# A change to a kernel

A Trainium2 kernel in raw Bass. Each change is traced through the code before it is run; then its result is given, and at the end why.

## The inputs

From the reference program:

~~~python
kernel_name = 'mk_cond_seq_d4_seqx_r4_6dd6c8'
~~~

The reference program's inputs, by name, type and shape:

~~~text
x: float32 [8, 256, 288]
cond_1152: float32 [8, 288]
L0_cond_w_adaln: float32 [288, 1728]
L0_cond_b_adaln: float32 [1728]
L0_cond_w_qkv: float32 [288, 864]
L0_cond_b_qkv: float32 [864]
L0_cond_w_proj: float32 [288, 288]
L0_cond_b_proj: float32 [288]
L0_cond_w_gate: float32 [288, 4]
L0_cond_w1: float32 [4, 288, 1152]
L0_cond_b1: float32 [4, 1152]
L0_cond_w2: float32 [4, 1152, 288]
L0_cond_b2: float32 [4, 288]
L1_cond_qkv_w: float32 [288, 864]
L1_cond_qkv_b: float32 [864]
L1_cond_proj_w: float32 [288, 288]
L1_cond_proj_b: float32 [288]
L1_cond_fc1_w: float32 [288, 1152]
L1_cond_fc1_b: float32 [1152]
L1_cond_fc2_w: float32 [1152, 288]
L1_cond_fc2_b: float32 [288]
L1_cond_ada_w: float32 [288, 1728]
L1_cond_ada_b: float32 [1728]
L2_cond_W_qkv: float32 [288, 864]
L2_cond_b_qkv: float32 [864]
L2_cond_W_proj: float32 [288, 288]
L2_cond_b_proj: float32 [288]
L2_cond_W_fc1: float32 [288, 1152]
L2_cond_b_fc1: float32 [1152]
L2_cond_W_fc2: float32 [1152, 288]
L2_cond_b_fc2: float32 [288]
L2_cond_W_ada: float32 [288, 1728]
L2_cond_b_ada: float32 [1728]
L3_cond_P: float32 [288, 64]
L3_cond_W: float32 [2016, 288]
L3_cond_b: float32 [2016]
~~~

## The kernel

This version passes the check below. Parts that the changes do not touch are left out, as marked.

~~~python
from collections import deque
from contextlib import ExitStack
import numpy as np
import concourse.bass as bass
from concourse import mybir
F32 = mybir.dt.float32
F16 = mybir.dt.float16
ALU = mybir.AluOpType
ACT = mybir.ActivationFunctionType
AX = mybir.AxisListType
B, T, C, NH, HD, HID, NE = 8, 256, 288, 16, 18, 1152, 4
NT = B * T // 128
WS = 64.0
QS = float(HD) ** -0.5
EPS = 1e-6
D = 64
NSQ = 12
AR = 12800
PRODUCTS = [(0, 0), (1, 1), (2, 2), (3, 0), (4, 1), (0, 3), (1, 4)]
LAT, FILL, TAB = 0.08, 0.15, 1.3
# ... lines 21 to 30 stand in the diff
    if isinstance(x, list):
        for y in x:
            yield from flat(y)
    else:
        yield x
class Step(dict):
    def __init__(self, kind, sem, first, value, fields):
        super().__init__(fields)
        self.kind, self.sem, self.first, self.value, self.end = kind, sem, first, value, 0.0
    def at(self, k):
        return (self.sem, self.first + k)
def ends(x):
    return max((s.end for s in flat(x)), default=0.0)
class Lane:
    def __init__(self, name):
        self.name, self.steps, self.clock = name, [], 0.0
class Wire:
    def __init__(self):
        self.clock = 0.0
    def land(self, kb, issue):
        self.clock = max(self.clock, issue + 0.2) + kb / 270
        return max(self.clock + 1.6, issue + 2.1)
class Ring:
    def __init__(self, items):
        self.items, self.free = items, [[] for _ in items]
    def take(self):
        i = min((i for i, f in enumerate(self.free) if f is not None), key=lambda i: ends(self.free[i]))
        last, self.free[i] = self.free[i], None
        return i, self.items[i], last
    def held(self):
        return all(f is None for f in self.free)
class Waits:
    def __init__(self, engine):
        self.engine, self.seen = engine, {}
    def wait_ge(self, *events):
        top = {}
        for x in flat(list(events)):
            sem, value = x if isinstance(x, tuple) else (x.sem, x.value)
            if self.seen.get(id(sem), 0) < value and (id(sem) not in top or top[id(sem)][1] < value):
                top[id(sem)] = (sem, value)
        for sem, value in top.values():
            self.seen[id(sem)] = value
            self.engine.wait_ge(sem, value)
def chain(*parts):
    for p in parts:
        yield from p
def slots(ring, n):
    asked = -1.0
    while True:
        free = sorted((f for f in ring.free if f is not None), key=ends)
        if len(free) < n:
            yield "wait"
        elif ends(free[n - 1]) <= asked or not free[n - 1]:
            return
        else:
            asked = ends(free[n - 1])
            yield list(free[n - 1])
def slot(ring):
    return slots(ring, 1)
# ... lines 90 to 104 stand in the diff
            mine = None
            for qu in some:
                if qu and all(x.end is not None for x in qu[0].deps):
                    begin = max(lane.clock, max((x.end for x in qu[0].deps), default=0.0) + LAT)
                    key = (begin if begin > lane.clock + NEAR else lane.clock, qu[0].index)
                    if mine is None or key < mine[0]:
                        mine = key, begin, qu
            if mine and (best is None or mine[1] < best[0]):
                best = mine[1], lane, mine[2]
        if best is None:
            return
        begin, lane, qu = best
        st = qu.popleft()
        if st.kind in TABLES and TABLES[st.kind] != table:
            table, begin = TABLES[st.kind], begin + TAB
        lane.clock = begin + st.cost
        st.end = lands(st, lane.clock)
        lane.steps.append(st)
def part(g, n):
    for _ in range(n):
        v = next(g, "end")
        if v == "end":
            return
        yield v
def run(g):
    for _ in g:
        pass
def program(nc, I, out, scr_ada, scr_v, scr_o, scr_w1, scr_w2):
    ctx = ExitStack()
    with ctx:
        def sb(name, shape, dt=F32):
            return ctx.enter_context(nc.sbuf_tensor(name, shape, dt))
        sems, counts = {}, {}
        def sem(name):
            if name not in sems:
                sems[name] = ctx.enter_context(nc.semaphore("s_" + name))
                counts[name] = 0
            return sems[name]
        wire = Wire()
# ... lines 144 to 150 stand in the diff
            st = Step(kind, s, counts[name], counts[name] + incs, fields)
            counts[name] += incs
            lane.clock = max(lane.clock, max((ends(v) for v in fields.values() if isinstance(v, (Step, list))), default=0.0) + LAT) + cost
# ... lines 154 to 159 stand in the diff
        def sooner(before, *choices):
            at = ends(before)
            return min(choices, key=lambda x: max(x[0].clock, at) + x[1])
        def mm_cost(n, cols, wide=1):
            return n * max(0.058, cols / 2230 * wide + 0.001)
        table = [None]
        def tables(kind):
            if table[0] != kind:
                table[0] = kind
                act.clock += TAB
        X = sb("X", [128, NT, C])
        XT = sb("XT", [128, 5, NT * 128], F16)
        W1 = sb("W1", [128, 5, HID], F16)
        W2 = sb("W2", [128, 19, C], F16)
        WQ = sb("WQ", [128, 5, 3 * C], F16)
        WP = sb("WP", [128, 5, C], F16)
        WG = sb("WG", [128, 5, NE], F16)
        STG = [sb(f"STG{i}", [128, 1152]) for i in range(3)]
        G1 = sb("G1", [128, 2, C])
        SC = sb("SC", [128, 3, 6, 3, B])
        FULL = [sb(f"FULL{i}", [128, 3, 256]) for i in range(2)]
        G2 = sb("G2", [128, 2, C])
        H = sb("H", [128, 2, 9, 2, 256], F16)
        ARENA = sb("ARENA", [128, AR], F16)
        QT = [sb(f"QT{i}", [128, 8, 256], F16) for i in range(2)]
        KT = [sb(f"KT{i}", [128, 8, 256], F16) for i in range(2)]
        V32 = [sb(f"V32_{i}", [128, 2, NH, 32]) for i in range(2)]
        QB = [sb(f"QB{i}", [128, NH, 64], F16) for i in range(2)]
        KB = [sb(f"KB{i}", [128, NH, 64], F16) for i in range(2)]
        SAME = sb("SAME", [128, 8], F16)
        WP1 = sb("WP1", [128, 4, C])
        G32 = [sb(f"G32_{i}", [128, 512]) for i in range(2)]
        TM = [sb(f"TM{i}", [128, C]) for i in range(2)]
        ONES = sb("ONES", [128, 128], F16)
        CT = sb("CT", [96, 3, B])
        CS = sb("CS", [96, 3, 32])
        PLUS = sb("PLUS", [96, 2])
        OSM = sb("OSM", [96, 2 * C])
        OS = [OSM[:, i * C:(i + 1) * C] for i in range(2)]
        IDF = sb("IDF", [128, 128])
        IDH = sb("IDH", [128, 128], F16)
        ID2 = sb("ID2", [128, D])
        STS = [sb(f"ST{w}", [128, 2, 6]) for w in range(2)]
        MVS = [sb(f"MV{w}", [128, 2, 2]) for w in range(2)]
        RSS = [sb(f"RS{w}", [128, 2, 2]) for w in range(2)]
        NMS = [sb(f"NMS{w}", [128, 2]) for w in range(2)]
        PH = sb("PH", [128, 2])
        NM = sb("NM", [128, 2, 2, 8], F16)
        MT = sb("MT", [32, 256], F16)
        DN = sb("DN", [128, 2, NH])
        LG = sb("LG", [128, NT, NE])
        CWA = sb("CW", [128, NT, NE])
        CWM = sb("CWM", [128, 4, NE])
        EV4 = sb("EV4", [128, 36])
        LT = sb("LT", [128, 4, 16])
        LM = sb("LM", [128, 4, 16])
        TRI = sb("TRI", [128, 16])
        L1 = sb("L1", [128, 4])
        EX = sb("EX", [128, 4, 2, D])
        EY = sb("EY", [128, 4, 2, D])
        EW = sb("EW", [128, 4, 2, D])
        AT = sb("AT", [D, C])
        TI = sb("TI", [D, D])
        NMK = sb("NMK", [D, D])
        HS = sb("HS", [D, 8])
        N2 = sb("N2", [D, 3])
        NB = sb("NB", [D, D])
        UT = sb("UT", [128, C])
        WU = sb("WU", [128, 5, D], F16)
        OT = sb("OT", [128, 4, 256])
        HP = sb("HP", [D, 1])
        HQS = sb("HQS", [D, 3 * C])
        HQ, SQ, BC = (HQS[:, k * C:(k + 1) * C] for k in range(3))
        NN = OSM[0:D, 0:4 * D].rearrange("p (a b) -> p a b", b=D)
        NP = OSM[0:D, 4 * D:6 * D].rearrange("p (a b) -> p a b", b=D)
        VR = OSM[0:96, 6 * D:9 * D].rearrange("p (k n) -> p k n", k=3)
        MGE = sb("MGE", [D, D])
        MLT = sb("MLT", [D, D])
        arena = ARENA[:, :]
        used = [0]
        def over(shape, dt=F32):
            n = int(np.prod(shape)) * (2 if dt == F32 else 1)
            a = arena[:, used[0]:used[0] + n]
            used[0] += n
            if dt == F32:
                a = a.bitcast(F32)
            if len(shape) == 2:
                a = a.rearrange("p (a b) -> p a b", b=shape[1])
            elif len(shape) == 3:
                a = a.rearrange("p (a b c) -> p a b c", b=shape[1], c=shape[2])
            return a
        E32 = [over([4, 512]) for _ in range(2)]
        V1 = over([2, C])
        YL = [over([2, C]) for _ in range(2)]
        YO = over([2, C])
        assert used[0] == AR, used[0]
        E1 = [E32[i // 2][:, 2 * (i % 2):2 * (i % 2) + 2, :] for i in range(4)]
        QF, KF = ([z[u][:, :, :].rearrange("p a b -> p (a b)") for u in range(2)] for z in (QT, KT))
        VF = [V32[u][:, :, :, :].rearrange("p a b c -> p (a b) c") for u in range(2)]
        Z = [STG[i][0:D, 0:256] for i in range(3)]
        MB = [STG[i][0:D, 256:256 + C] for i in range(3)]
        OUT = [STG[i][:, 544:544 + 2 * C].rearrange("p (a c) -> p a c", c=C) for i in range(3)]
        STG += [H[:, :, :, :, :].rearrange("p v a b c -> p (v a b c)")[:, 2304 * i:2304 * i + 2304].bitcast(F32) for i in range(4)]
        P = [ctx.enter_context(nc.psum_tensor(f"P{i}", [128, 512], F32))[:, :] for i in range(8)]
        rP = Ring(range(8))
        rYL = [Ring([0]), Ring([1])]
        rE, rE1, rTM, rF, rG, rOS, rSTG = Ring([0, 1]), Ring(range(4)), Ring([0, 1]), Ring([0, 1]), Ring([0, 1]), Ring([0, 1]), Ring(range(7))
        XW = [[] for _ in range(NT)]
        XR = [[] for _ in range(NT)]
        TW = [[] for _ in range(NT)]
        TR = [[] for _ in range(NT)]
        consts = do(pool, "consts", 3.2, incs=1)
        zeros = do(dve, "zeros", 0.4)
        xt_ones = do(pool, "xt_ones", 5.5, incs=7)
        dconsts = do(dve, "dconsts", 4.4, after=consts)
        c_in = do(sp, "c_in", 0.1, incs=16)
        def x_load(lane, b):
            if b < B and not XW[2 * b]:
                XW[2 * b] = XW[2 * b + 1] = [do(lane, "x_in", 0.45, incs=16, raises=f"x_in{b}", b=b)]
        x_load(act, 0)
        silu = do(act, "silu", 0.5, src=c_in, zero=zeros)
        tok = {}
        cond_done = []
        def cond_rows(w, bias, n, dst, plus, name, wide, L=None):
            w_v = w.rearrange("(k p) n -> p k n", p=96)
            stores, total = [], n // C
            for k in range(0, total, wide):
                some = range(min(wide, total - k))
                yield from slots(rSTG, len(some))
                held = [rSTG.take() for _ in some]
                bufs = tuple(i for i, _, _ in held)
                ld = [do(sp, "cond_in", 0.5 + 1.1 * (g == 0), raises=f"stg{i}", incs=16 + 16 * len(some) * (g == 0), bufs=bufs, g=g,
                         w=w_v[:, :, (k + g) * C:(k + g + 1) * C], bias=tuple(bias[(k + x) * C:(k + x + 1) * C] for x in some), free=free) for g, (i, _, free) in enumerate(held)]
                yield
                yield from slot(rP)
                _, j, pf = rP.take()
                m = do(pe, "cond_mm", 0.95, bufs=bufs, j=j, src=ld, silu=silu, free=pf)
                yield [m]
                o, _, of = rOS.take()
                a = do(dve, "cond_add", 0.45, bufs=bufs, j=j, o=o, plus=plus(k, len(some)), mm=m, src=ld, free=of)
                rP.free[j] = [a]
                for i in bufs:
                    rSTG.free[i] = [m, a]
                yield [a]
                last = []
                some = [g for g in some if L is None or k + g in (2, 5)]
                if some:
                    last.append(do(sp, "cond_out", 0.1, raises=f"os{o}", incs=16 * len(some), o=o, gs=tuple(some), dst=tuple(dst[:, (k + g) * C:(k + g + 1) * C] for g in some), src=a))
                    stores = [x for x in stores if x.sem is not last[0].sem] + last
                if L is not None:
                    yield from slot(rP)
                    _, j, pf = rP.take()
                    m = do(pe, "cond_T", 0.4, o=o, n=32 * len(bufs), j=j, src=a, free=pf)
                    rOS.free[o] = last + [m]
                    yield [m]
                    c = do(act, "cond_cols", 0.65, L=L, k=k, n=len(bufs), j=j, src=m)
                    rP.free[j] = [c]
                    for g in range(len(bufs)):
                        tok["cols", L, k + g] = c
                else:
                    rOS.free[o] = last
                for g in some:
                    tok[name, k + g] = list(stores)
                yield
            cond_done.append(stores)
        def split_cols(dst, before, w, cols, scales, bias, eager=False):
            done, loads = [], []
            def load(blk):
                yield from slot(rSTG)
                i, _, free = rSTG.take()
                n = 1 if blk < 2 else 3 + (bias is not None)
                loads.append((i, do(sp, "w_in", 0.45 if blk < 2 else 1.85, raises=f"stg{i}", incs=16 * n, i=i, blk=blk, w=w, cols=cols, bias=bias, free=free)))
            for blk in range(3):
                for x in range(3) if eager and blk == 0 else () if eager else (blk,):
                    yield from load(x)
                yield
                i, ld = loads[blk]
                fin = []
                for a, b, s in scales:
                    if blk < 2:
                        x = do(act, "w_hi", 0.15 + (b - a) * 0.00085, dst=dst, blk=blk, a=a, b=b, scale=s, i=i, src=ld, free=before)
                        y = do(dve, "w_lo", 0.1 + (b - a) * 0.0011, dst=dst, blk=blk, a=a, b=b, scale=s, i=i, src=ld, hi=x, free=before)
                        fin += [x, y]
                    else:
                        x = do(act, "w_hi3", 0.15 + (b - a) * 0.00085, dst=dst, rows=96 if bias is None else 128, a=a, b=b, scale=s, i=i, src=ld, free=before)
                        y = do(dve, "w_lo3", 0.1 + (b - a) * 0.0011, dst=dst, rows=32 if bias is None else 64, a=a, b=b, scale=s, i=i, src=ld, hi=x)
                        fin += [x, y]
                        if bias is not None:
                            x = do(act, "w_bias", 0.15 + (b - a) * 0.00085, dst=dst, a=a, b=b, scale=s, i=i, src=ld, lo=y)
                            fin += [x, y]
                if blk == 2 and bias is None:
                    fin.append(do(dve, "w_zero", 0.45, dst=dst, cols=cols, free=before))
                rSTG.free[i] = fin
                done += fin
                yield
            tok["split"] = done
        LW = [dict(q=("L0_w_qkv", "L0_b_qkv"), p=("L0_w_proj", "L0_b_proj"), a=("L0_w_adaln", "L0_b_adaln"), act=ACT.Gelu_apprx_tanh),
# ... lines 357 to 368 left out
        def wp_load(L):
            w, b = LW[L]["p"]
            if L == 1:
                tok["wp", L] = [do(sp, "wp1_in", 0.1, incs=80, w=I[w], bias=I[b], zero=xt_ones)]
# ... lines 373 to 430 left out
        def copy(kind, c_act, c_dve, **fields):
            lane, c = sooner([v for v in fields.values() if isinstance(v, (Step, list))], (act, c_act), (dve, c_dve))
            return do(lane, kind, c, raises=f"{kind}_{lane.name}", **fields)
        def to_columns(b, y, full):
# ... lines 435 to 444 left out
            for t in (2 * b, 2 * b + 1):
                TW[t], TR[t] = [xt_ones, hi, lo], []
            tok["read"] = [m]
            yield
        def layernorm(w, L, b, sc, sh, mixed=False):
            i, _, free = rYL[w].take()
            aggr = []
            for n in range(2):
                t = 2 * b + n
                s = do(dve, "ln_stats", 0.45, w=w, n=n, t=t, x=XW[t], free=tok.get(("st", w)))
                aggr.append(do(dve, "ln_aggr", 0.13, w=w, n=n, src=s, free=tok.get(("mv", w))))
            tok["st", w] = list(aggr)
            p = do(pool, "ln_eps", 0.74, w=w, src=aggr, free=tok.get(("mv", w)))
# ... lines 458 to 476 left out
            f = copy("full", 1.42 + BIAS, 1.42, L=L, b=b, sc=sc, sh=sh, mixed=mixed, i=i, js=(j, j2), src=m, cols=cols, free=ff)
            rP.free[j], rP.free[j2] = [f], [f]
            yield [f]
            hi = copy("m_hi", 0.9 + BIAS, 0.68, b=b, i=i, src=f, free=before)
            yield [hi]
            lane, cost = sooner([hi], (pool, 3.0), (dve, 1.6))
            lo = do(lane, "m_lo", cost, raises=f"m_lo_{lane.name}", incs=3 if lane is pool else 1, b=b, i=i, src=hi, free=before)
            rF.free[i] = [lo]
            for t in (2 * b, 2 * b + 1):
                TW[t], TR[t] = [xt_ones, hi, lo], []
            yield
        def prep_tokens(b, u, wr_v, full_q, full_k):
# ... lines 489 to 492 left out
            def turned(g, name, full, last, free):
# ... lines 494 to 499 left out
                v = copy("tq" if name == "q" else "tk", 0.97 + BIAS, 1.14, u=u, g=g, j=j, src=m, free=free)
                rP.free[j] = [v]
                made[name].append(v)
# ... lines 503 to 509 left out
        def maxima_tokens(b):
# ... lines 511 to 513 left out
            def maxima(first):
                for c in range(first, 4, 2):
# ... lines 516 to 520 left out
                    for n, jj in enumerate((j, j2)):
                        v = do(dve, "t_top", 0.62, c=c, n=n, j=jj, src=m, free=nm_rd[0])
                        rP.free[jj] = [v]
                        mx.append(v)
# ... lines 525 to 542 left out
        def prep(L, b):
# ... lines 544 to 561 left out
            def values(n):
# ... lines 563 to 566 left out
                if L == 1:
                    a = copy("tv", 0.42 + BIAS, 0.45, n=n, j=j, src=m, free=v1_rd[0])
                else:
                    a = copy("v", 0.42 + BIAS, 0.45, u=u, n=n, j=j, src=m, free=v32_rd[u])
                rP.free[j] = [a]
                wr_v.append(a)
                yield
            def heads(n, s, name, full, last, made):
# ... lines 575 to 582 left out
                full.append([a, d])
# ... lines 584 to 590 left out
                m = do(pe, "qk_T", mm_cost(8, 128), name=name, n=n, j=j, src=[a, d], free=pf, ind=tok.get("ind"))
                last[n] = [m]
                yield [m]
                v = copy("qt" if name == "q" else "kt", 0.93 + BIAS, 0.62, u=u, n=n, j=j, src=m, free=(qt_rd if name == "q" else kt_rd)[u])
                rP.free[j] = [v]
                made.append(v)
# ... lines 597 to 608 left out
        def maxima_rows(L, b):
# ... lines 610 to 613 left out
            def maxima(first):
                for c in range(first, 8, 2):
# ... lines 616 to 620 left out
                    for par, jj in enumerate((j, j2)):
                        v = do(dve, "top", 0.62, c=c, par=par, j=jj, src=m, free=nm_rd[0])
                        rP.free[jj] = [v]
                        mx.append(v)
# ... lines 625 to 639 left out
        def attend_tokens(b):
# ... lines 641 to 643 left out
            if b == 0:
                for i in range(4):
                    rE1.free[i] = list(rE.free[i // 2])
# ... lines 647 to 654 left out
            for c in range(5):
                if c < 4:
# ... lines 657 to 664 left out
                    for n, jj in enumerate((j, j2)):
                        ready.append(do(act, "t_exp", 0.5, j=jj, i=i, n=n, src=m, free=ef))
# ... lines 667 to 670 left out
                if late:
                    yield list(late[2])
# ... lines 673 to 684 left out
                    evs.append(copy("t_out", 0.38 + BIAS, 0.42, c=c0, i=raw, j=jo, src=m2, free=ef if c0 == 0 else None))
# ... lines 686 to 692 left out
        def settle_tokens(b):
# ... lines 694 to 704 left out
            def spread(first):
                for c in range(first, 4, 2):
# ... lines 707 to 709 left out
                    ms_.append(m)
                    yield [m]
                    outs.append(do(dve, "t_norm", 0.48, c=c, i=raw, j=j, src=m, raw=evs[c], free=ot_rd[0]))
# ... lines 713 to 715 left out
            rE1.free[kr] = list(ms_)
            rE1.free[raw] = list(outs)
# ... lines 718 to 720 left out
        def attend(L, b):
# ... lines 722 to 734 left out
            def exps(c, s, js, m, ef):
                tables("exp")
                got = []
                for par, j in enumerate(js):
                    got.append(do(act, "exps", 0.5, j=j, s=s, h=(2 * c + par) % 4, src=m, free=ef))
# ... lines 740 to 745 left out
            def evict(g, j, m):
                v = copy("ot", 0.51 + BIAS, 0.63, g=g, j=j, src=m, free=ot_rd[0])
                rP.free[j] = [v]
                turned.append(v)
            jo, jf, late = None, None, None
            for g in range(4):
# ... lines 752 to 755 left out
                for c in (2 * g, 2 * g + 1):
# ... lines 757 to 762 left out
                    if late:
                        yield list(late[-1])
# ... lines 765 to 781 left out
            yield list(ready)
# ... lines 783 to 789 left out
        def settle(L, b):
# ... lines 791 to 796 left out
            def normal(n):
# ... lines 798 to 800 left out
                tr.append(m)
# ... lines 802 to 805 left out
                outs.append(v)
                yield
            yield (normal(0), normal(1))
            ot_rd[0], dn_rd[0], yo_rd[0] = tr, list(outs), None
            tok["o", L, b] = outs
            yield
        def finish(L, b):
# ... lines 813 to 820 left out
            for n in range(2):
# ... lines 822 to 824 left out
                if L == 1:
                    m = do(pe, "t_proj", 1.25, n=n, j=j, o=tok["o", 1, b], w=tok["wp", 1], free=pf)
                    ms_.append(m)
# ... lines 828 to 855 left out
        def gates(c4):
            lg = [tok["lg", t] for t in range(4 * c4, 4 * c4 + 4)]
            top = do(dve, "g_top", 0.45, incs=2, c=c4, lg=lg, free=tok.get("cw"))
# ... lines 859 to 861 left out
        def up(L, e, c, vs):
            acts, lows = [], []
            def activate():
# ... lines 865 to 869 left out
                lows.append((v, m, gi, a))
            def low():
                v, m, gi, a = lows.pop(0)
                lane, cost = sooner([a], (pool, 1.3 if m < 8 else 0.8), (dve, 0.7 if m < 8 else 0.45))
                d = do(lane, "h_lo", cost, raises=f"h_lo_{lane.name}", v=v, m=m, gi=gi, src=a, free=h_rd[v])
                rG.free[gi] = [d]
                hw[v].append([a, d])
            turns["asks"].add("gelu")
            held = False
            for v in vs:
                hw[v] = []
                xt = [TW[t] for t in (4 * c + 2 * v, 4 * c + 2 * v + 1)]
                for m in range(0, 9, 2):
# ... lines 883 to 893 left out
                    acts.append((v, m, j, mt))
# ... lines 895 to 906 left out
        def down(L, e, c, vs):
            for n in range(4):
# ... lines 909 to 925 left out
                if n % 2:
                    h_rd[v] = [mt]
                    if not any((k, d) == (L, c) and v in some for k, _, d, some in ms.todo[1:]):
# ... lines 929 to 1065 left out
        def rotated(first):
# ... lines 1067 to 1069 left out
            for b in range(first, B, 2):
# ... lines 1071 to 1089 left out
                for n in range(2):
# ... lines 1091 to 1095 left out
                    ds.append(v)
# ... lines 1097 to 1105 left out
        class Stream:
            def __init__(self):
                self.todo, order = [], [0, 1, 2, 3]
                for L in range(3):
                    for c in range(4):
                        for e in order if L == 0 else [0]:
                            for vs in SPLIT.get((L, c), [(0, 1)]):
                                self.todo.append((L, e, c, vs))
                        order = order[::-1]
# ... lines 1115 to 1159 left out
        class Line:
            def __init__(self, gen, rank, after=()):
                self.gen, self.rank, self.when, self.before, self.over = gen, rank, ends(list(after)), 0.0, False
# ... lines 1163 to 1169 left out
            def step(self):
                newest[0] = 0.0
# ... lines 1172 to 1176 left out
                if v == "wait":
                    self.when = max(self.when, pe.clock) + 0.3
# ... lines 1179 to 1184 left out
                self.when = self.before if v == "free" else ends(v) if isinstance(v, list) else newest[0]
                self.before = newest[0]
        def deal(lines):
            while True:
# ... lines 1189 to 1191 left out
                now = [x for x in todo if x.when <= pe.clock + SLACK]
                best = min(now, key=lambda x: x.rank) if now else min(todo, key=lambda x: x.when)
# ... lines 1194 to 1214 left out
        wire.clock = 0.0
# ... lines 1216 to 1241 left out
        def _(e):
# ... lines 1243 to 1249 left out
            def cond_T(st):
                n = st["n"]
                q.wait_ge(consts, st["src"], st["free"])
# ... lines 1253 to 1262 left out
            def xb_T(st):
                (j, j2), y = st["js"], st["y"]
                q.wait_ge(consts, st["full"], st["free"])
# ... lines 1266 to 1359 left out
            def o_T(st):
                n = st["n"]
                q.wait_ge(consts, st["src"], st["free"])
# ... lines 1363 to 1389 left out
            def pairs(st):
                q.wait_ge(consts, st["src"], st["free"])
# ... lines 1392 to 1397 left out
            def hh_mm(st):
                c = st["c"]
                q.wait_ge(consts, st["src"], st["free"])
# ... lines 1401 to 1454 left out
        def _(e):
# ... lines 1456 to 1462 left out
            def d_consts(st):
                q.wait_ge(consts)
# ... lines 1465 to 1629 left out
            def g_mix(st):
# ... lines 1631 to 1638 left out
                q.wait_ge(consts, st.at(2))
# ... lines 1640 to 1676 left out
            def e_poly(st):
# ... lines 1678 to 1680 left out
                q.wait_ge(consts, st["src"])
# ... lines 1682 to 1698 left out
            def hh_step(st):
# ... lines 1700 to 1706 left out
                q.wait_ge(consts, st.at(2))
# ... lines 1708 to 1710 left out
            def hh_v(st):
                q.wait_ge(consts, st["src"], st["root"], st["zero"])
# ... lines 1713 to 1722 left out
            def n_low(st):
                q.wait_ge(consts, st["src"])
# ... lines 1725 to 1908 left out
        def _(e):
# ... lines 1910 to 1929 left out
            def xt_ones(st):
                q.wait_ge(consts)
# ... lines 1932 to 1946 left out
            def ln_pow(st):
                w = st["w"]
                q.wait_ge(consts, st["src"])
# ... lines 1950 to 1989 left out
            work = dict(consts=consts_, xt_ones=xt_ones, ln_eps=ln_eps, ln_pow=ln_pow, ln_mean=ln_mean, m_lo=m_lo, x_add=x_add,
# ... lines 1991 to 1994 left out
        def _(e):
# ... lines 1996 to 2010 left out
            def cond_out(st):
                q.wait_ge(st["src"])
                for g, dst in zip(st["gs"], st["dst"]):
# ... lines 2014 to 2126 left out
~~~

## The check

Each version is built for the chip and then run in the instruction-level simulator with its race detector on. The run must end, and the outputs must be finite and agree with the reference within bounds. A version can fail by a data race, a semaphore race, a deadlock, NaN or inf, wrong values, a read of memory that it has not written, or a refusal by the build. The simulator fills memory that was never written with NaN and refuses most reads of bytes that still belong to an earlier tile.

## Change 1, to the kernel above

~~~diff
--- before.py
+++ after.py
@@ -21,10 +21,11 @@
 SIZES = dict(x_in=295, w_in=442, cond_in=345, w2_in=442, w_back=1400, w_keep=1400, g1_in=147, g2_in=295, tv_in=295, tv_out=295, out=295, v_in=640, wp1_in=350, p_in=74)
 AHEAD = 3
 NEAR = 0.1
+MIX = 0.25
 LATE = ("dconsts",)
 TABLES = dict(exps="exp", t_exp="exp", g_exp="exp", gelu="gelu", silu="silu")
 SPLIT = {(2, 3): [(0,), (1,)]}
-SLACK, BIAS = -0.5, 0.2
+SLACK, BIAS = -0.6, 0.2
 def flat(x):
     if x is None:
         return
@@ -90,15 +91,28 @@
 def two(ring):
     return slots(ring, 2)
 def by_readiness(lanes, lands):
-    queues, table = [], None
+    queues, table, order = [], None, []
     for lane in lanes:
         some = {}
         for k, st in enumerate(lane.steps):
             st.index, st.end = k + 100000 * (st.kind in LATE), None
             name = "dma" if lane.name == "sp" else "table" if st.kind in TABLES else id(st.sem)
             some.setdefault(name, deque()).append(st)
+            order.append(st)
         queues.append(list(some.values()))
         lane.steps, lane.clock = [], 0.0
+    then = {}
+    for some in queues:
+        for qu in some:
+            for a, b in zip(qu, list(qu)[1:]):
+                then.setdefault(id(a), []).append(b)
+    for st in order:
+        for x in st.deps:
+            then.setdefault(id(x), []).append(st)
+    for st in sorted(order, key=lambda st: -st.number):
+        st.rest = st.cost + max((x.rest for x in then.get(id(st), [])), default=0.0) + LAT + (st.kb / 270 + 1.6 if st.kb else 0.0)
+    for st in order:
+        st.index = -st.rest + MIX * st.begun
     while True:
         best = None
         for lane, some in zip(lanes, queues):
@@ -144,7 +158,7 @@
         def lands(st, at):
             return wire.land(st.kb, at) if st.kb else at + (FILL if st.lane is pe else 0.0)
         pe, dve, act, pool, sp = (Lane(n) for n in ("pe", "dve", "act", "pool", "sp"))
-        newest = [0.0]
+        newest, number = [0.0], [0]
         def do(lane, kind, cost, raises=None, incs=1, **fields):
             name = raises or kind
             s = sem(name)
@@ -154,6 +168,8 @@
             st.kb, st.lane = SIZES.get(kind, 8) if incs >= 16 else 0, lane
             st.end = lands(st, lane.clock)
             newest[0] = max(newest[0], st.end)
+            number[0] += 1
+            st.number, st.begun = number[0], lane.clock - cost
             st.cost, st.deps = cost, [x for v in fields.values() if isinstance(v, (Step, list, tuple)) for x in flat(v) if isinstance(x, Step)]
             lane.steps.append(st)
             return st
~~~

### Trace

**Step 1. The diff, hunk by hunk.**
- Hunk 1: adds `MIX = 0.25`; `SLACK` goes from -0.5 to -0.6, read in `deal`.
- Hunk 2: `by_readiness` collects `order`, builds the successor map `then`, computes `st.rest`, and overwrites `st.index` with `-st.rest + MIX * st.begun`. It touches the order of `lane.steps` on all five lanes.
- Hunk 3: adds the counter `number`.
- Hunk 4: `do` stamps `st.number` and `st.begun`. No buffer, bank, shape or instruction is added. Semaphore values are still fixed in `do` from `counts[name]`.

**Step 2. Does the new Python run?**
`st.rest` is computed by falling `st.number`. A successor in `then` is either a later member of the same queue or a step that names `x` in its fields. Both are created later, so their `rest` is set first, provided `lane.steps` is in creation order at the call. `do` appends in that order. The call site of `by_readiness` is left out. `number` is bound before `do` is defined. `st.kb`, `st.cost` and `st.deps` are all set in `do`. No build error follows from the printed lines.

**Step 3. What still constrains the order?**
A step is placed only as the head of its queue and only when `all(x.end is not None for x in qu[0].deps)`. Queues are `"dma"` for all of sp, `"table"` for the `TABLES` kinds, and otherwise one per `id(st.sem)`.
- sp order is unchanged for a given trace.
- Steps of one lane that raise one semaphore stay in creation order, so the counts rise in the order `do` numbered them. For example, `ln_stats` values 1, 2, 3 stay n=0, n=1, next call.
- Each table kind raises its own name and all share one FIFO.

The reorder opens no semaphore race on compute lanes.

**Step 4. What has the index lost?**
Before, `key = (begin if begin > lane.clock + NEAR else lane.clock, qu[0].index)` broke ties by creation order. An earlier-created step that was ready always went first, except `dconsts`. Now ties go to the longest remaining path. Any order that rested on creation position, and not on `deps`, can flip. The offset `100000 * (st.kind in LATE)` is also overwritten.

**Step 5. Are there waits that are not in `deps`?**
`st.deps` is built only from `fields`. Several handlers wait on `consts` directly: `q.wait_ge(consts, st["src"], st["free"])` in `cond_T`, `o_T`, `pairs`, `hh_mm`; `q.wait_ge(consts)` in `xt_ones` and `d_consts`; `q.wait_ge(consts, st["src"])` in `ln_pow`. For waiters on PE and DVE, this is harmless if pool executes `consts` first. For waiters on pool itself (`xt_ones`, `ln_pow`), `consts` must stand earlier in the same instruction stream, or the engine waits for an increment that lies behind it.

**Step 6. The first pick on pool.**
The lines are `consts = do(pool, "consts", 3.2, incs=1)` and `xt_ones = do(pool, "xt_ones", 5.5, incs=7)`. Neither has fields, so both have empty `deps`. They raise different semaphores, so they head different queues. At `lane.clock = 0`, each has `begin = max(0, 0 + LAT) = 0.08`, which is not above `0 + NEAR = 0.1`. Both keys are `(0.0, index)`. Before the change the indices were 0 and 1, and `consts` went first. Now:
- `consts`: `begun` = (0.08 + 3.2) − 3.2 = 0.08, MIX term 0.02.
- `xt_ones`: clock max(3.28, 0.08) + 5.5 = 8.78, `begun` = 3.28, MIX term 0.82.

`xt_ones` goes first when rest(xt_ones) − rest(consts) > 0.8.

**Step 7. rest(xt_ones).**
It is 5.58 plus the largest `rest` among its successors. The printed uses are `TW[t], TR[t] = [xt_ones, hi, lo], []` in `layernorm` and `to_columns`, read through `xt = [TW[t] ...]` in `up`, and `zero=xt_ones` on `wp1_in`. Thus `xt_ones` precedes the readers of `XT` from the first layernorm onward. Behind those lie three layers over B = 8, four experts in layer 0, and FIFO chains per semaphore. This is close to the whole length of the kernel.

**Step 8. rest(consts).**
It is 3.28 plus the largest `rest` among steps that name `consts` in a field. The only printed one is `dconsts = do(dve, "dconsts", 4.4, after=consts)`, giving 3.28 + 4.48 + rest(successors of `dconsts`). If nothing names `dconsts`, this is 7.76, far below step 7. If something does, the start is 7.76 against 5.58, so `consts` stays first only when the successors of `dconsts` reach within about 3.0 (2.18 + 0.8) of the first `XT` reader's `rest`.

The other uses of `dconsts` are left out. Two printed facts bear on it. `dconsts` is in `LATE`, which marks it as not wanted early. The early steps whose fields are printed (`silu`, `cond_mm`, `cond_add`, `cond_T`, `ln_stats`, `ln_aggr`, `ln_eps`, `full`, `m_hi`, `m_lo`) name neither `consts` nor `dconsts`. `cond_T` takes `o, n, j, src, free` and waits on `consts` only in its handler. On the printed lines `consts` has a short tail and `xt_ones` takes the first place on pool.

**Step 9. Execution with that order.**
The pool stream begins with `xt_ones`, whose first line is `q.wait_ge(consts)`, that is `s_consts >= 1`. `Waits.seen` is empty, so the wait is emitted. The only step that raises `s_consts` is `consts`, now behind it in the same stream. The Trainium skill, page "PSUM — Partial Sum Buffer", states that the GpSimdE queue is strict FIFO, so the later instructions do not pass the wait. The semaphore stays 0. `d_consts` on DVE and `cond_T` on PE wait on the same value and stall as well.

**Step 10. `dconsts` without `LATE`.**
It keeps `after=consts` in `deps`, so it is placed after `consts` has an end time. An earlier place on DVE only delays later steps by 4.4. A reader of its outputs that relied on lane position cannot be checked, because those lines are left out.

**Step 11. `SLACK` = -0.6.**
It changes which line `deal` steps next, and so the ring slots taken and the creation order. `take` returns the slot's `last` users, and these pass into `free=`. The waits follow the new assignment. No fault shows here.

**Step 12. Other same-lane orders.**
`w_lo3` and `w_bias` carry no `free=before`, but they depend on `hi=x` and `lo=y`, which lead to `w_hi3` with `free=before`. `cond_add` names `mm`, `src` and `free`. These are closed by `deps`. Unprinted steps that rested on creation order could race, but that is possible only, and it lies later in the run.

**Step 13. Weighing.**
The strongest finding is the hidden wait on `consts` inside `xt_ones`, with nothing in `deps` to keep `consts` ahead once creation order stops breaking the tie. It occurs at the first instruction on pool and does not depend on run-time timing. A race from lost creation order ranks below it. The doubt is an unseen early use of `consts` or `dconsts` as a field, which would raise rest(consts) enough to keep it first. The forecast is a deadlock at the start of the pool stream.

Verdict before the run: it deadlocks (chance of passing: 17 in 100).

### Result

The version deadlocked.

~~~text
DeadlockException: Deadlock detected!
simulate(): machine quiescent with 17 timeline(s) still parked — deadlock:
  Core 0: PL waits for an instruction of its own.
  Core 0: PL is stuck at I-20926 (Memset, kernel.py:1948): s_consts (Sem100) is 0 
~~~

## Trying a fix

Steps 5, 6 and 9 found this fault: PL is stuck at I-20926, the Memset at line 1948 behind `q.wait_ge(consts)` in `xt_ones`, with `s_consts` (Sem100) at 0. The new `st.index` line exposed it; `xt_ones` must name `consts` as a dependency.

~~~diff
--- before.py
+++ after.py
@@ -287,5 +287,5 @@
         consts = do(pool, "consts", 3.2, incs=1)
         zeros = do(dve, "zeros", 0.4)
-        xt_ones = do(pool, "xt_ones", 5.5, incs=7)
+        xt_ones = do(pool, "xt_ones", 5.5, incs=7, after=consts)
         dconsts = do(dve, "dconsts", 4.4, after=consts)
         c_in = do(sp, "c_in", 0.1, incs=16)
~~~

With `after=consts`, `xt_ones` cannot be placed until `consts` has an end, and `consts` inherits its long `rest`. `ln_pow` also waits on `consts` unnamed, but its inputs come later than 0.08, so `consts` should precede it. Semaphore counts and space stay equal; planned times shift by 0.08, which may change slots. The remaining risk is another order, in left-out lines, that rested on creation position and that this deadlock hid. Chance of passing: 77 in 100.

The patched version passed the check.

The run confirms the cure in the simulator; the patched version was not run on a chip. The added dependency is one the handler already waits for, so it rules out no order that could have run. That `ln_pow` leaves `consts` unnamed and that its inputs "come later than 0.08" are both guesses, since its `do` call is left out. If neither a field, nor a chain of `deps`, nor a later ready time puts `consts` before it, it needs the same mend. `SLACK` and the ranking were not tested apart.

## Why change 1 failed

The rule comes from the code: between two queues of a lane, only `deps` and the start times bind the order that `by_readiness` gives. A handler's wait on another step of its own engine is therefore safe under every ranking only where a field, a chain of `deps` and queue order, their one shared queue, or the start times put that step first. Before the change the tie at equal start times fell to creation order, which kept `consts` ahead of `xt_ones`.

A chip would hang too (not run): the Trainium skill, page "PSUM — Partial Sum Buffer", gives the GpSimdE queue as strict FIFO, so the increment behind the wait never runs.

The trace in hindsight. Steps 5, 6 and 9 decided it and hold. One clause of step 1 is false: the new index does not touch the order on all five lanes, since sp is a single `"dma"` queue taken from its head, as step 3 itself notes.

Step 7's "close to the whole length of the kernel" was an estimate, and step 8 rested on left-out uses of `consts` and `dconsts`. The result settles that doubt: no unseen field kept `consts` ahead. The open points of steps 2, 10, 11 and 12 (call site, `dconsts` without `LATE`, `SLACK`, races from lost creation order) produced no failure in the patched version, which keeps all those lines; that holds for the simulator only.

To carry over. When a change replaces creation order as a list scheduler's tie-break, list every wait a handler emits on a step that is absent from its declared dependencies. Where waiter and incrementer share an engine, and no chain of dependencies or shared queue orders them, compute which the new key places first. Where they do not share one, look for a cycle of waits that the new order closes.
